# A change to a kernel

A Trainium2 kernel in raw Bass. Each change is traced through the code before it is run; then its result is given, and at the end why.

## The inputs

From the reference program:

~~~python
kernel_name = 'mk_lm_tower_d1_tok_ids1024_r4_bd1f98'
~~~

The reference program's inputs, by name, type and shape:

~~~text
x: int32 [32, 128]
L0_tok_emb0: float32 [5000, 256]
L0_tok_emb1: float32 [5000, 64]
L0_tok_emb2: float32 [40000, 16]
L0_tok_emb3: float32 [217735, 4]
L0_tok_proj0: float32 [256, 256]
L0_tok_proj1: float32 [256, 64]
L0_tok_proj2: float32 [256, 16]
L0_tok_proj3: float32 [256, 4]
L0_attn_W_kqv: float32 [256, 768]
L0_attn_b_kqv: float32 [768]
L0_attn_W_proj: float32 [256, 256]
L0_attn_b_proj: float32 [256]
L0_attn_slopes: float32 [16]
L0_ffn_gate_weight: float32 [32, 256]
L0_ffn_gate_up_proj: float32 [32, 384, 256]
L0_ffn_down_proj: float32 [32, 256, 192]
~~~

## The kernel

This version passes the check below. Parts that the changes do not touch are left out, as marked.

~~~python
import concourse.bass as bass
from concourse import mybir
from contextlib import ExitStack
def kernel_body(
    nc: bass.Bass,
    tokens: bass.AP,
    emb0: bass.AP,
    emb1: bass.AP,
    emb2: bass.AP,
    emb3: bass.AP,
    proj0: bass.AP,
    proj1: bass.AP,
    proj2: bass.AP,
    proj3: bass.AP,
    w_kqv: bass.AP,
    b_kqv: bass.AP,
    w_proj: bass.AP,
    b_proj: bass.AP,
    slopes: bass.AP,
    gate_weight: bass.AP,
    gate_up_proj: bass.AP,
    down_proj: bass.AP,
    out: bass.AP,
):
    fp32, bf16, i32 = mybir.dt.float32, mybir.dt.bfloat16, mybir.dt.int32
    fp32r = mybir.dt.float32r
    ALU = mybir.AluOpType
    ACT = mybir.ActivationFunctionType
    AX = mybir.AxisListType
    P = 128
    NB, S = tokens.shape
    DM = emb0.shape[1]
    KC = DM // P
    NTOK = NB * S
    EMBS = [emb0, emb1, emb2, emb3]
    PROJS = [proj0, proj1, proj2, proj3]
    WIDTHS = [e.shape[1] for e in EMBS]
    STARTS = [sum(WIDTHS[:n]) for n in range(4)]
    FIRST_ID = [sum(e.shape[0] for e in EMBS[:n]) for n in range(4)]
    EW = sum(WIDTHS)
    ER = EW - KC * P
    H = slopes.shape[0]
    D = DM // H
    NC = 4
    HC = H // NC
    PAIRS = P // (2 * D)
    NE, F2, _ = gate_up_proj.shape
    F = F2 // 2
    F1 = F - P
    CAP = 256
    CC = CAP // P
    XW = DM + NE
    NEG = 1e30
    BIG = float(1 << 24)
    EPS = 1e-5
    QSCALE = -float(D) ** -0.5
    def head_of(c, j):
        return (j // 2) * 2 * PAIRS + 2 * c + j % 2
    xrow = nc.dram_tensor("xrow", (NTOK + CAP, XW), fp32).ap()
    counts_dram = nc.dram_tensor("counts_dram", (NB, NE, S), bf16).ap()
    ctx = ExitStack()
    with ctx:
        def sb(name, shape, dt=fp32):
            return ctx.enter_context(nc.sbuf_tensor(name, shape, dt))
        def pb(name, shape, dt=fp32):
            return ctx.enter_context(nc.psum_tensor(name, shape, dt))
        def sem(name):
            return ctx.enter_context(nc.semaphore(name))
# ... lines 69 to 156 left out
        before = sb("before", [NB, 2, CAP])
# ... lines 158 to 173 left out
        dn = sb("dn", [P, 2, KC, F])
        dnT = sb("dnT", [P, 2, 2, DM])
        silu_a = sb("silu_a", [P, CAP])
        silu_b = sb("silu_b", [F1, CAP])
        hT_a = sb("hT_a", [P, CAP])
        hT_b = sb("hT_b", [F1, CAP])
        eo = sb("eo", [P, 2, CC, DM])
        bank = [pb(f"bank{n}", [P, 512]) for n in range(8)]
# ... lines 182 to 196 left out
        guT_ps = bank[4:6]
        dnT_ps = bank[6]
        xgT_ps = bank[7]
        weights_in = sem("weights_in")
# ... lines 201 to 250 left out
        rs2_ready = sem("rs2_ready")
        ln2_ready = sem("ln2_ready")
        ln2T_done = sem("ln2T_done")
        ln2T_copied = sem("ln2T_copied")
        logit_done = sem("logit_done")
        logit_copied = sem("logit_copied")
        top8_ready = sem("top8_ready")
        nmax_ready = sem("nmax_ready")
        rest_ready = sem("rest_ready")
        mask_ready = sem("mask_ready")
        seen_ready = sem("seen_ready")
        ex_ready = sem("ex_ready")
        exm_ready = sem("exm_ready")
        rsum_ready = sem("rsum_ready")
        row_ready = sem("row_ready")
        cnt_done = sem("cnt_done")
        cnt_copied = sem("cnt_copied")
        h1_out = [sem(f"h1_out{n}") for n in range(2)]
        row_out = [sem(f"row_out{n}") for n in range(2)]
        cnt_out = [sem(f"cnt_out{n}") for n in range(2)]
        cum_in = sem("cum_in")
        cum_clear = sem("cum_clear")
        slots_ready = sem("slots_ready")
        before_ready = sem("before_ready")
        onehot_ready = sem("onehot_ready")
        rows_done = sem("rows_done")
        count_ready = sem("count_ready")
        row_a = sem("row_a")
        row_b = sem("row_b")
        row_c = sem("row_c")
        rows_ready = sem("rows_ready")
        gidx_copied = sem("gidx_copied")
        sidx_copied = sem("sidx_copied")
        xg_in = [sem(f"xg_in{n}") for n in range(2)]
        gu_in = [sem(f"gu_in{n}") for n in range(2)]
        dn_in = [sem(f"dn_in{n}") for n in range(2)]
        guT_done = sem("guT_done")
        dnT_done = sem("dnT_done")
        wT_copied_act = sem("wT_copied_act")
        wT_copied_dve = sem("wT_copied_dve")
        xgT_done = sem("xgT_done")
        guT_rounded = sem("guT_rounded")
        xgT_rounded = sem("xgT_rounded")
        xgT_copied = sem("xgT_copied")
        wcol_ready = sem("wcol_ready")
        gate_done = sem("gate_done")
        silu_ready = sem("silu_ready")
        hT_ready = sem("hT_ready")
        eo_done = sem("eo_done")
        eo_ready = sem("eo_ready")
        added = [sem(f"added{n}") for n in range(2)]
        block = ctx.enter_context(nc.Block())
        AHEAD, BEHIND = 3, 3
        FULL_LO, FULL_HI = BEHIND + 3, NB - AHEAD - 1
        def steps(eng, step):
            for i in range(-AHEAD, FULL_LO):
                step(i, i % 2, lambda lag, i=i: 0 <= i + lag < NB)
            with eng.Fori(FULL_LO // 2, FULL_HI // 2) as t:
                for par in range(2):
                    step(2 * t + par, par, lambda lag: True)
            for i in range(FULL_HI, NB + BEHIND):
                step(i, i % 2, lambda lag, i=i: 0 <= i + lag < NB)
        def known(v):
            return isinstance(v, int)
        def wait(eng, s, v):
            if not known(v) or v > 0:
                eng.wait_ge(s, v)
        @block.sync
        def _(sp):
            sp.dma_start(ids_rows[:], tokens).then_inc(ids_in, 16)
            for n in range(4):
                sp.dma_start(proj_rows[:, :, STARTS[n]:STARTS[n] + WIDTHS[n]],
                             PROJS[n].rearrange("(c p) d -> p c d", p=P)).then_inc(small_in, 16)
            sp.dma_start(gate_rows[:], gate_weight).then_inc(small_in, 16)
            sp.dma_start(bias_rows[:], b_kqv.rearrange("(c p) -> c p", p=P)).then_inc(small_in, 16)
            sp.dma_start(slopes_b[:], slopes.partition_broadcast(P)).then_inc(small_in, 16)
            sp.dma_start(wkqv[:], w_kqv.rearrange("(c p) n -> p c n", p=P)).then_inc(weights_in, 16)
            sp.dma_start(wproj[:], w_proj.rearrange("(c p) n -> p c n", p=P)).then_inc(weights_in, 16)
            sp.dma_start(vbias[:], b_kqv[2 * DM:3 * DM].partition_broadcast(P)).then_inc(weights_in, 16)
            sp.dma_start(pbias[:], b_proj.partition_broadcast(P)).then_inc(weights_in, 16)
            sp.wait_ge(zeros_ready, 1)
            sp.dma_start(xrow[NTOK:NTOK + CAP, :].rearrange("(c p) w -> p c w", p=P), zeros[:]).then_inc(spare_out, 16)
            sp.dma_start(out[NTOK:NTOK + CAP, :].rearrange("(c p) w -> p c w", p=P),
                         zeros[:, :, 0:DM]).then_inc(spare_out, 16)
            def load(e, p, t):
                if not (known(e) and e < 2):
                    wait(sp, guT_done, e - 1)
                    wait(sp, dnT_done, e - 1)
                rows = gate_up_proj[bass.ds(e, 1), :, :].rearrange("e (a f) h -> f (e a) h", a=2)
                sp.dma_start(gu[:, p, 0:3:2, :], rows[0:P, :, :]).then_inc(gu_in[p], 16)
                for a in range(2):
                    sp.dma_start(gu[a * F1:(a + 1) * F1, p, 1, :], rows[P:F, a, :]).then_inc(gu_in[p], 16)
                sp.dma_start(dn[:, p, :, :], down_proj[bass.ds(e, 1), :, :].rearrange("e (c p) f -> p (e c) f", p=P)
                             ).then_inc(dn_in[p], 16)
            load(0, 0, 0)
            load(1, 1, 0)
            def step(i, par, has):
                if has(-3):
                    b, p = i - 3, 1 - par
                    wait(sp, row_ready, b + 1)
                    sp.dma_start(xrow[bass.ds(b * S, S), :], xr[:, p, :]).then_inc(row_out[p], 16)
                if has(-1):
                    b, p = i - 1, 1 - par
                    wait(sp, h1_ready, b + 1)
                    sp.dma_start(out[bass.ds(b * S, S), :], h1[:, p, :]).then_inc(h1_out[p], 16)
                if has(-3):
                    b, p = i - 3, 1 - par
                    wait(sp, cnt_copied, b + 1)
                    sp.dma_start(counts_dram[bass.ds(b, 1), :, :].rearrange("b e s -> e (b s)"),
                                 cnt[:, p, :]).then_inc(cnt_out[p], 16)
            steps(sp, step)
            for n in range(2):
                sp.wait_ge(cnt_out[n], 16 * NB // 2)
            sp.dma_start(cum[:], counts_dram).then_inc(cum_in, 16)
            sp.dma_start(cum_p[1:NB, :, :], counts_dram[0:NB - 1, :, :]).then_inc(cum_in, 16)
            with sp.Fori(1, NE // 2) as t:
                for p in range(2):
                    load(2 * t + p, p, t)
            for n in range(2):
                sp.wait_ge(added[n], 16 * CC * NE // 2)
        @block.gpsimd
        def _(pool):
# ... lines 373 to 385 left out
            def prepare_gather(b, p, t):
                wait(pool, embT_done, b - 1)
                wait(pool, gathered[p], 64 * t)
                nc.gpsimd.tensor_copy(idx[:, p, :], ids_all[:, bass.ds(b, 1), :].rearrange("p b n -> p (b n)")
                                      ).then_inc(idx_copied, 1)
                nc.gpsimd.memset(emb[:, p, :], 0.0).then_inc(emb_clear, 1)
                wait(pool, emb_clear, b + 1)
                wait(pool, idx_copied, b + 1)
            def gather(p):
                for n in range(4):
                    nc.gpsimd.indirect_dma_start(
                        out=emb[:, p, STARTS[n]:STARTS[n] + WIDTHS[n]], out_offset=None, in_=EMBS[n],
                        in_offset=bass.IndirectOffsetOnAxis(ap=idx[:, p, n:n + 1], axis=0),
                        bounds_check=EMBS[n].shape[0] - 1, oob_is_err=False).then_inc(gathered[p], 16)
            def step(i, par, has, t):
                if has(3):
# ... lines 402 to 424 left out
            for i in range(-AHEAD, FULL_LO):
                if i == 0:
                    pool.wait_ge(weights_in, 64)
                step(i, i % 2, lambda lag, i=i: 0 <= i + lag < NB, lambda lag, i=i: (i + lag) // 2)
            with pool.Fori(FULL_LO // 2, FULL_HI // 2) as t:
                for par in range(2):
                    step(2 * t + par, par, lambda lag: True, lambda lag: t + (par + lag) // 2)
            for i in range(FULL_HI, NB + BEHIND):
                step(i, i % 2, lambda lag, i=i: 0 <= i + lag < NB, lambda lag, i=i: (i + lag) // 2)
# ... lines 434 to 437 left out
            def fetch(e, p, t):
                wait(pool, rows_ready, e + 1)
                wait(pool, xg_in[p], 16 * CC * t)
                wait(pool, xgT_done, e - 1)
# ... lines 442 to 446 left out
                for c in range(CC):
                    nc.gpsimd.indirect_dma_start(
                        out=xg[:, p, c, :], out_offset=None, in_=xrow,
                        in_offset=bass.IndirectOffsetOnAxis(ap=gidx[:, p, c:c + 1], axis=0),
                        bounds_check=NTOK + CAP - 1, oob_is_err=False).then_inc(xg_in[p], 16)
            def add(e, p, t):
                if known(e) and e == 0:
                    pass
                else:
                    wait(pool, added[1 - p], 16 * CC * (t + p))
                nc.gpsimd.tensor_copy(sidx[:, p, :], rows_all[:, bass.ds(e, 1), :].rearrange("p e c -> p (e c)")
# ... lines 458 to 461 left out
                for c in range(CC):
                    nc.gpsimd.indirect_dma_start(
                        out=out, out_offset=bass.IndirectOffsetOnAxis(ap=sidx[:, p, c:c + 1], axis=0),
                        in_=eo[:, p, c, :], in_offset=None, bounds_check=NTOK + CAP - 1, oob_is_err=True,
                        compute_op=ALU.add).then_inc(added[p], 16)
            fetch(0, 0, 0)
            fetch(1, 1, 0)
            for p in range(2):
                fetch(2 + p, p, 1)
                add(p, p, 0)
            with pool.Fori(1, NE // 2 - 1) as t:
                for p in range(2):
                    fetch(2 * t + 2 + p, p, t + 1)
# ... lines 475 to 478 left out
        def _(act):
            def exps(i, p, c):
                wait(act, min_ready, NC * i + c + 1)
                for j in range(HC):
                    last = nc.scalar.activation(sc[:, p, c, j, :], sc[:, p, c, j, :], ACT.Exp,
                                                bias=mn[:, p, c, j:j + 1], scale=-1.0)
                last.then_inc(prob_ready, 1)
            def probT_copy(i, c):
                wait(act, probT_done, NC * i + c + 1)
                wait(act, pv_done, NC * i + c - 1)
                nc.scalar.copy(pT[:, c % 2, :, :], probT_ps[c % 2][:].rearrange("p (j s) -> p j s", j=HC)
                               ).then_inc(probT_copied, 1)
            def step(i, par, has):
                if has(2):
                    b, p = i + 2, par
                    wait(act, embT_done, b + 1)
                    nc.scalar.copy(embT[:, p, 0:KC * P], embT_ps[:, 0:KC * P])
                    nc.scalar.copy(embT[0:ER, p, KC * P:], embT_ps[0:ER, KC * P:(KC + 1) * P]).then_inc(embT_copied, 1)
                if has(0):
                    exps(i, par, 0)
                if has(-3):
                    b, p = i - 3, 1 - par
                    wait(act, nmax_ready, b + 1)
                    nc.scalar.activation(ex[:, p, :], logits[:, p, :], ACT.Exp, bias=nmax[:, p, :]).then_inc(ex_ready, 1)
                if has(2):
                    b = i + 2
                    wait(act, h_done, b + 1)
                    nc.scalar.copy(h_all[:, bass.ds(b, 1), :].rearrange("p b n -> p (b n)"), h_ps).then_inc(h_copied, 1)
                if has(0):
                    exps(i, par, 1)
                if has(1):
                    b, p = i + 1, 1 - par
                    wait(act, ln1T_done, b + 1)
                    nc.scalar.copy(ln1T[:, p, :], ln1T_ps).then_inc(ln1T_copied, 1)
                if has(0):
                    probT_copy(i, 0)
                if has(0):
                    exps(i, par, 2)
                if has(-1):
                    b, p = i - 1, 1 - par
                    wait(act, yT_done, b + 1)
                    nc.scalar.copy(yT[:, p, :], yT_ps).then_inc(yT_copied, 1)
                if has(0):
                    probT_copy(i, 1)
                    exps(i, par, 3)
                    probT_copy(i, 2)
                if has(1):
                    b, p = i + 1, 1 - par
                    wait(act, qk_ready, b + 1)
                    nc.scalar.copy(q_hi[:, p, :, :], qT[:, p, :, :])
                    nc.scalar.copy(k_hi[:, p, :, :, :], kT[:, p, :, :, :]).then_inc(qk_hi_ready, 1)
                if has(-2):
                    b, p = i - 2, par
                    wait(act, ln2T_done, b + 1)
                    nc.scalar.copy(ln2T[:, p, :], ln2T_ps).then_inc(ln2T_copied, 1)
                if has(0):
                    probT_copy(i, 3)
            act.wait_ge(zeros_ready, 1)
            nc.scalar.copy(cum_p[0:1, :, :], zeros[0:1, 0, 0:S].unsqueeze(1).to_broadcast([1, NE, S])).then_inc(cum_clear, 1)
            steps(act, step)
            def weights(e, p):
                wait(act, guT_done, e + 1)
                for c in range(KC):
                    last = nc.scalar.copy(guT_hi[:, p, c, :], guT_ps[c][:, 0:F2])
                last.then_inc(guT_rounded, 1)
                wait(act, dnT_done, e + 1)
                nc.scalar.copy(dnT[:, p, 0, :], dnT_ps[:, 0:DM])
                nc.scalar.copy(dnT[0:F1, p, 1, :], dnT_ps[0:F1, DM:2 * DM]).then_inc(wT_copied_act, 1)
            def tokens(e, p):
                wait(act, xgT_done, e + 1)
                nc.scalar.copy(xgT_hi[:, p, :, :], xgT_ps[:].rearrange("p (c s) -> p c s", c=KC)).then_inc(xgT_rounded, 1)
            def silus(e):
                wait(act, gate_done, 3 * e + 2)
                wait(act, hT_ready, e)
                nc.scalar.activation(silu_a[:], gate_ps, ACT.Silu)
                nc.scalar.activation(silu_b[:], mixed_ps[0:F1, :], ACT.Silu).then_inc(silu_ready, 1)
            def weigh(e, p, t):
                wait(act, eo_done, e + 1)
                wait(act, wcol_ready, e + 1)
                wait(act, added[p], 16 * CC * t)
                for c in range(CC):
                    last = nc.scalar.activation(eo[:, p, c, :], eo_ps[:, c * DM:(c + 1) * DM], ACT.Copy,
                                                scale=wcol[:, p, c:c + 1])
                last.then_inc(eo_ready, 1)
            def expert(e, p, t, more):
                if more:
                    weights(e + 1, 1 - p)
                silus(e)
                if more:
                    tokens(e + 1, 1 - p)
                weigh(e, p, t)
            weights(0, 0)
            tokens(0, 0)
            for p in range(2):
                expert(p, p, 0, True)
            with act.Fori(1, NE // 2 - 1) as t:
                for p in range(2):
                    expert(2 * t + p, p, t, True)
            expert(NE - 2, 0, NE // 2 - 1, True)
            expert(NE - 1, 1, NE // 2 - 1, False)
        @block.vector
        def _(dve):
            v = nc.vector
            chain = [0]
            def link(ins):
                chain[0] += 1
                ins.then_inc(dve_step, 1)
                dve.wait_ge(dve_step, chain[0])
            dve.wait_ge(ids_in, 16)
            v.tensor_copy(ids_f[:], ids_rows[:]).then_inc(ids_float, 1)
            v.memset(zeros[:], 0.0).then_inc(zeros_ready, 1)
            v.memset(ones[:], 1.0)
            v.memset(seen[:, 1, :], 0.0)
            v.memset(vv[:, :, :, D:D + 1], 1.0)
            dve.wait_ge(pool_const, 1)
            v.tensor_copy(upper[:], upper_f[:])
            link(v.tensor_copy(rel[:], rel_i[:]))
            dve.wait_ge(setup_T, 1)
            link(v.tensor_copy(ids_t[:], bank[3][:, 0:NB]))
            for n in range(4):
                v.tensor_scalar(low[:, n, :], ids_t[:], float(FIRST_ID[n]), BIG, ALU.is_lt, ALU.mult)
                last = v.tensor_scalar(shifted[:, n, :], ids_t[:], -float(FIRST_ID[n]), None, ALU.add)
            link(last)
            v.tensor_tensor(ids_all[:].rearrange("p b n -> p n b"), low[:], shifted[:], ALU.add).then_inc(ids_ready, 1)
            v.tensor_scalar(later[:], rel[:], 0.0, NEG, ALU.is_gt, ALU.mult)
            link(v.tensor_scalar(part_b[:], part_i[:], D, None, ALU.bitwise_and))
            link(v.tensor_scalar(even[:], part_b[:], 0.0, None, ALU.is_equal))
            v.tensor_scalar(odd[:], even[:], -1.0, 1.0, ALU.mult, ALU.add)
            dve.wait_ge(small_in, 16 * 7)
            link(v.tensor_scalar(slopes_n[:], slopes_b[:], -1.0, None, ALU.mult))
            dve.wait_ge(setup_T, 2)
            v.tensor_copy(projT[:], bank[0][:].rearrange("p (c n) -> p c n", c=KC))
            v.tensor_copy(projT_r[:], bank[1][0:ER, 0:DM]).then_inc(proj_ready, 1)
            v.tensor_copy(gateT[:], bank[2][:, 0:KC * NE].rearrange("p (c n) -> p c n", c=KC))
            link(v.tensor_copy(bias_t[:], bank[2][:, 128:128 + 3 * KC]))
            v.tensor_scalar(qbias[:], bias_t[:, KC:2 * KC], QSCALE, None, ALU.mult)
            v.tensor_scalar(kbias_even[:], bias_t[:, 0:KC], even[:], None, ALU.mult)
            v.tensor_scalar(kbias_odd[:], bias_t[:, 0:KC], odd[:], None, ALU.mult)
# ... lines 617 to 623 left out
            def scores(i, p, c):
                n = NC * i + c
                wait(dve, score_done, n + 1)
                if c == 0:
                    wait(dve, pv_done, NC * (i - 1))
                v.tensor_tensor(sc[:, p, c, :, :], score_ps[c % 2][:].rearrange("p (j s) -> p j s", j=HC),
                                bias_neg[:, c, :, :], ALU.add).then_inc(score_read, 1)
            def minima(i, p, c):
                wait(dve, score_read, NC * i + c + 1)
                v.tensor_reduce(mn[:, p, c, :], sc[:, p, c, :, :], axis=AX.X, op=ALU.min).then_inc(min_ready, 1)
            def step(i, par, has, t):
                b0, p0 = i, par
# ... lines 636 to 718 left out
                    v.tensor_tensor(q_lo[:, p1, :, :], qT[:, p1, :, :], q_hi[:, p1, :, :], ALU.subtract).then_inc(q_lo_ready, 1)
                if has(-1):
                    wait(dve, h1_ready, m1 + 1)
                    v.bn_stats(st2[:, q1, :], h1[:, q1, :]).then_inc(st2_done, 1)
                    wait(dve, st2_done, m1 + 1)
                if has(2):
                    wait(dve, rs1_ready, b2 + 1)
                    wait(dve, ln1T_done, b2 - 1)
                    v.tensor_scalar(ln1[:, p2, :], h_all[:, bass.ds(b2, 1), :].rearrange("p b n -> p (b n)"),
                                    mv1[:, p2, 0:1], rs1[:, p2, :], ALU.subtract, ALU.mult).then_inc(ln1_ready, 1)
                if has(-1):
                    v.bn_aggr(mv2[:, q1, :], st2[:, q1, :]).then_inc(mv2_done, 1)
                    wait(dve, mv2_done, m1 + 1)
                    v.tensor_scalar(ve2[:, q1, :], mv2[:, q1, 1:2], EPS, None, ALU.add).then_inc(var2_ready, 1)
                if has(-2):
                    wait(dve, logit_done, m2 + 1)
                    v.tensor_copy(logits[:, q2, :], logit_ps).then_inc(logit_copied, 1)
                    wait(dve, logit_copied, m2 + 1)
                if has(-3):
                    wait(dve, cnt_done, m3 + 1)
                    wait(dve, cnt_out[q3], 16 * t(-3))
                    v.tensor_scalar(cnt[:, q3, :], cnt_ps, float(CAP), None, ALU.min).then_inc(cnt_copied, 1)
                if has(-1):
                    wait(dve, rs2_ready, m1 + 1)
                    wait(dve, row_out[q1], 16 * t(-1))
                    v.tensor_scalar(xr[:, q1, 0:DM], h1[:, q1, :], mv2[:, q1, 0:1], rs2[:, q1, :],
                                    ALU.subtract, ALU.mult).then_inc(ln2_ready, 1)
            for i in range(-AHEAD, FULL_LO):
                step(i, i % 2, lambda lag, i=i: 0 <= i + lag < NB, lambda lag, i=i: (i + lag) // 2)
            with dve.Fori(FULL_LO // 2, FULL_HI // 2) as t:
                for par in range(2):
                    step(2 * t + par, par, lambda lag: True, lambda lag: t + (par + lag) // 2)
            for i in range(FULL_HI, NB + BEHIND):
                step(i, i % 2, lambda lag, i=i: 0 <= i + lag < NB, lambda lag, i=i: (i + lag) // 2)
            def weights(e, p):
                wait(dve, guT_rounded, e + 1)
                for c in range(KC):
                    last = v.tensor_tensor(guT_lo[:, p, c, :], guT_ps[c][:, 0:F2], guT_hi[:, p, c, :], ALU.subtract)
                last.then_inc(wT_copied_dve, 1)
            v.tensor_copy(slot_row[:], slot_i[:])
            v.memset(seq_col[:, 1:2], 1.0)
            v.tensor_copy(seq_col[:, 0:1], seq_i[:])
            v.tensor_copy(slotp[:], slotp_i[:])
            v.tensor_scalar(spare[:], slotp_i[:], float(NTOK - P), None, ALU.add).then_inc(slots_ready, 1)
            dve.wait_ge(slots_ready, 1)
            weights(0, 0)
            dve.wait_ge(cum_in, 32)
            def spread(e, p):
                wait(dve, onehot_ready, e - 1)
                v.tensor_scalar(before[:, p, :], slot_row[:], cum_p[:, bass.ds(e, 1), S - 1:S].rearrange("b e s -> b (e s)"),
                                None, ALU.is_lt).then_inc(before_ready, 1)
                wait(dve, before_ready, e + 1)
                wait(dve, rows_done, e - 1)
                v.scalar_tensor_tensor(onehot[:, p, :], slot_row[:],
                                       cum[:, bass.ds(e, 1), S - 1:S].rearrange("b e s -> b (e s)"),
                                       before[:, p, :], ALU.is_lt, ALU.subtract).then_inc(onehot_ready, 1)
            def number(e, p):
                wait(dve, rows_done, e + 1)
                for c in range(CC):
                    v.tensor_scalar(le[:, p, c, :], cumrow_ps[:, c, :], slotp[:, c:c + 1], None, ALU.is_le, ALU.add,
                                    accum_out=nle[:, p, c:c + 1])
                v.tensor_tensor(t_a[:, p, :], base_ps[:, :, 1], spare[:], ALU.mult).then_inc(row_a, 1)
                wait(dve, row_a, e + 1)
                v.tensor_tensor(t_b[:, p, :], spare[:], t_a[:, p, :], ALU.subtract).then_inc(row_b, 1)
                v.tensor_tensor(t_c[:, p, :], base_ps[:, :, 0], nle[:, p, :], ALU.add).then_inc(row_c, 1)
                wait(dve, row_b, e + 1)
                wait(dve, row_c, e + 1)
                v.tensor_tensor(rows_all[:, bass.ds(e, 1), :].rearrange("p e c -> p (e c)"), t_b[:, p, :], t_c[:, p, :],
                                ALU.add).then_inc(rows_ready, 1)
            def take_weights(e, p, t):
                wait(dve, xg_in[p], 16 * CC * (t + 1))
                wait(dve, eo_ready, e - 1)
                v.tensor_copy(wcol[:, p, :], xg[:, p, :, bass.ds(e + DM, 1)].rearrange("p c o -> p (c o)")
                              ).then_inc(wcol_ready, 1)
            def gates(e):
                wait(dve, silu_ready, e + 1)
                wait(dve, gate_done, 3 * e + 3)
                wait(dve, eo_done, e)
                v.tensor_tensor(hT_a[:], silu_a[:], up_ps, ALU.mult)
                v.tensor_tensor(hT_b[:], silu_b[:], mixed_ps[F1:P, :], ALU.mult).then_inc(hT_ready, 1)
            def tokens_rest(e, p):
                wait(dve, xgT_rounded, e + 1)
                v.tensor_tensor(xgT_lo[:, p, :, :], xgT_ps[:].rearrange("p (c s) -> p c s", c=KC), xgT_hi[:, p, :, :],
                                ALU.subtract).then_inc(xgT_copied, 1)
            spread(0, 0)
            number(0, 0)
            spread(1, 1)
            number(1, 1)
            take_weights(0, 0, 0)
            tokens_rest(0, 0)
            spread(2, 0)
            def expert(e, p, t):
                if not known(e) or e + 2 < NE:
                    number(e + 2, p)
                if not known(e) or e + 1 < NE:
                    weights(e + 1, 1 - p)
                if not known(e) or e + 3 < NE:
                    spread(e + 3, 1 - p)
                gates(e)
                if not known(e) or e + 1 < NE:
                    take_weights(e + 1, 1 - p, t + p)
                    tokens_rest(e + 1, 1 - p)
            for e in range(2):
                expert(e, e % 2, e // 2)
            with dve.Fori(1, NE // 2 - 2) as t:
                for p in range(2):
                    expert(2 * t + p, p, t)
            for e in range(NE - 4, NE):
                expert(e, e % 2, e // 2)
        @block.tensor
        def _(pe):
            mm, tr = nc.tensor.matmul, nc.tensor.transpose
            pe.wait_ge(pool_const, 1)
            pe.wait_ge(ids_float, 1)
            tr(bank[3][:, 0:NB], ids_f[:], ident[0:NB, 0:NB]).then_inc(setup_T, 1)
            pe.wait_ge(small_in, 16 * 7)
            for c in range(KC):
                for r in range(KC):
                    tr(bank[0][:, c * DM + r * P:c * DM + (r + 1) * P], proj_rows[:, r, c * P:(c + 1) * P], ident[:])
            for r in range(KC):
                tr(bank[1][0:ER, r * P:(r + 1) * P], proj_rows[:, r, KC * P:EW], ident[:])
                tr(bank[2][:, r * NE:(r + 1) * NE], gate_rows[:, r * P:(r + 1) * P], ident[0:NE, 0:NE])
            tr(bank[2][:, 128:128 + 3 * KC], bias_rows[:], ident[0:3 * KC, 0:3 * KC]).then_inc(setup_T, 1)
            pe.wait_ge(proj_ready, 1)
            def transposed(dst, src, done):
                for c in range(KC):
                    last = tr(dst[:, c * P:(c + 1) * P], src[:, c * P:(c + 1) * P], ident[:])
                last.then_inc(done, 1)
            def score(i, p, c):
                n = NC * i + c
                if c == 0:
                    wait(pe, q_lo_ready, i + 1)
                    wait(pe, k_lo_ready, i + 1)
                wait(pe, score_read, n - 1)
                if c == 1:
                    wait(pe, v_ready, i + 1)
                rows = slice(2 * D * c, 2 * D * (c + 1))
                parts = ((q_hi, k_hi), (q_lo, k_hi), (q_hi, k_lo))
                for r in range(KC):
                    for n, (q, k) in enumerate(parts):
                        last = mm(score_ps[c % 2][:, r * 2 * S:(r + 1) * 2 * S], q[rows, p, r, :],
                                  k[rows, p, r, :, :].rearrange("p a s -> p (a s)"), start=(n == 0), stop=(n == len(parts) - 1))
                last.then_inc(score_done, 1)
            def probT(i, p, c):
                n = NC * i + c
                wait(pe, prob_ready, n + 1)
                wait(pe, probT_copied, n - 1)
                for j in range(HC):
                    last = tr(probT_ps[c % 2][:, j * S:(j + 1) * S], sc[:, p, c, j, :], ident[:])
                last.then_inc(probT_done, 1)
            def pv(i, p, c):
                if c == 0:
                    wait(pe, v_ready, i + 1)
                    wait(pe, y_ready, i)
                wait(pe, probT_copied, NC * i + c + 1)
                for j in range(HC):
                    n = head_of(c, j)
                    last = mm(y_ps[:, n, :], pT[:, c % 2, j, :], vv[:, p, n, :], start=True, stop=True)
                last.then_inc(pv_done, 1)
            def qk(i, par, n, w):
                b, p = i + 1, 1 - par
                if n == 0:
                    wait(pe, ln1T_copied, b + 1)
                    wait(pe, score_read, NC * b - 1)
                for r in range(KC):
                    o = (n * KC + r) * S
                    for c in range(KC):
                        last = mm(bank[0][:, o:o + S], w[:, c, r * P:(r + 1) * P],
                                  ln1T[:, p, c * P:(c + 1) * P], start=(c == 0), stop=(c == KC - 1))
                if n == 1:
                    last.then_inc(qk_done, 1)
            def step(i, par, has, t):
# ... lines 891 to 910 left out
                if has(2):
                    b, p = i + 2, par
                    wait(pe, embT_copied, b + 1)
                    for c in range(KC):
                        mm(h_ps, embT[:, p, c * P:(c + 1) * P], projT[:, c, :], start=(c == 0), stop=False)
                    mm(h_ps, embT[0:ER, p, KC * P:(KC + 1) * P], projT_r[:], start=False, stop=True).then_inc(h_done, 1)
                if has(-1):
                    pv(i - 1, 1 - par, 3)
# ... lines 919 to 931 left out
                if has(-1):
                    b, p = i - 1, 1 - par
                    wait(pe, y_ready, b + 1)
                    wait(pe, ln1T_copied, min(b + 3, NB) if known(b) else b + 3)
                    transposed(yT_ps, y[:, p, :], yT_done)
                if has(0):
# ... lines 938 to 954 left out
                if has(-2):
                    b, p = i - 2, par
                    wait(pe, ln2_ready, b + 1)
                    wait(pe, h_copied, NB if known(b) and b + 5 > NB else b + 5)
                    transposed(ln2T_ps, xr[:, p, 0:DM], ln2T_done)
                if has(0):
                    probT(i, par, 3)
                if has(-3):
                    b, p = i - 3, 1 - par
                    wait(pe, seen_ready, b + 1)
                    wait(pe, cnt_copied, b)
                    wait(pe, logit_copied, b + 1)
                    wait(pe, h1_ready, min(b + 3, NB) if known(b) else b + 3)
                    mm(cnt_ps, mask[:, p, :], upper[:], start=True, stop=False)
                    mm(cnt_ps, seen[:, 1 - p, :], ones[:], start=False, stop=True).then_inc(cnt_done, 1)
                if has(-2):
                    b, p = i - 2, par
                    wait(pe, ln2T_copied, b + 1)
                    wait(pe, logit_copied, b)
                    wait(pe, cnt_copied, b - 1)
                    wait(pe, h1_ready, min(b + 2, NB) if known(b) else b + 2)
                    for c in range(KC):
                        last = mm(logit_ps, ln2T[:, p, c * P:(c + 1) * P], gateT[:, c, :], start=(c == 0), stop=(c == KC - 1))
                    last.then_inc(logit_done, 1)
            for i in range(-AHEAD, FULL_LO):
                if i == -1:
                    pe.wait_ge(setup_ready, 1)
                step(i, i % 2, lambda lag, i=i: 0 <= i + lag < NB, lambda lag, i=i: (i + lag) // 2)
            with pe.Fori(FULL_LO // 2, FULL_HI // 2) as t:
                for par in range(2):
                    step(2 * t + par, par, lambda lag: True, lambda lag: t + (par + lag) // 2)
            for i in range(FULL_HI, NB + BEHIND):
                step(i, i % 2, lambda lag, i=i: 0 <= i + lag < NB, lambda lag, i=i: (i + lag) // 2)
            pe.wait_ge(cnt_copied, NB)
            def rows(e, p):
                wait(pe, onehot_ready, e + 1)
                wait(pe, rows_ready, e)
                wait(pe, hT_ready, e - 2)
                for c in range(CC):
                    mm(cumrow_ps[:, c, :], onehot[:, p, c * P:(c + 1) * P],
                       cum[:, bass.ds(e, 1), :].rearrange("b e s -> b (e s)"), start=True, stop=True)
                for c in range(CC):
                    last = mm(base_ps[:, c, :], onehot[:, p, c * P:(c + 1) * P], seq_col[:], start=True, stop=True)
                last.then_inc(rows_done, 1)
            def weightsT(e, p, t):
                wait(pe, gu_in[p], 48 * (t + 1))
                wait(pe, wT_copied_act, e)
                wait(pe, wT_copied_dve, e)
                for c in range(KC):
                    for m in range(F2 // P):
                        last = tr(guT_ps[c][:, m * P:(m + 1) * P], gu[:, p, m, c * P:(c + 1) * P], ident[:])
                last.then_inc(guT_done, 1)
                wait(pe, dn_in[p], 16 * (t + 1))
                for c in range(KC):
                    tr(dnT_ps[:, c * P:(c + 1) * P], dn[:, p, c, 0:P], ident[:])
                    last = tr(dnT_ps[0:F1, DM + c * P:DM + (c + 1) * P], dn[:, p, c, P:F], ident[:])
                last.then_inc(dnT_done, 1)
            def tokensT(e, p, t):
                wait(pe, xg_in[p], 16 * CC * (t + 1))
                wait(pe, xgT_copied, e)
                for k in range(KC):
                    for c in range(CC):
                        last = tr(xgT_ps[:, k * CAP + c * P:k * CAP + (c + 1) * P], xg[:, p, c, k * P:(k + 1) * P], ident[:])
                last.then_inc(xgT_done, 1)
            def gate_up(e, p):
                wait(pe, wT_copied_act, e + 1)
                wait(pe, wT_copied_dve, e + 1)
                wait(pe, xgT_copied, e + 1)
                wait(pe, hT_ready, e)
                wait(pe, rows_ready, min(e + 3, NE) if known(e) else e + 3)
                parts = [(w, x, k) for k in range(KC) for w, x in ((guT_hi, xgT_hi), (guT_lo, xgT_hi), (guT_hi, xgT_lo))]
                for m, dst in enumerate((gate_ps, mixed_ps, up_ps)):
                    for n, (w, x, k) in enumerate(parts):
                        last = mm(dst, w[:, p, k, m * P:(m + 1) * P], x[:, p, k, :], start=(n == 0), stop=(n == len(parts) - 1))
                    last.then_inc(gate_done, 1)
            def down(e, p):
                wait(pe, hT_ready, e + 1)
                wait(pe, eo_ready, e)
                for c in range(CC):
                    cs = slice(c * P, (c + 1) * P)
                    o = eo_ps[:, c * DM:(c + 1) * DM]
                    mm(o, hT_a[:, cs], dnT[:, p, 0, :], start=True, stop=False)
                    last = mm(o, hT_b[:, cs], dnT[0:F1, p, 1, :], start=False, stop=True)
                last.then_inc(eo_done, 1)
            weightsT(0, 0, 0)
            pe.wait_ge(cum_in, 32)
            rows(0, 0)
            rows(1, 1)
            tokensT(0, 0, 0)
            def expert(e, p, t):
                if not known(e) or e + 2 < NE:
                    rows(e + 2, p)
                if not known(e) or e + 1 < NE:
                    weightsT(e + 1, 1 - p, t + p)
                gate_up(e, p)
                if not known(e) or e + 1 < NE:
                    tokensT(e + 1, 1 - p, t + p)
                down(e, p)
            for e in range(2):
                expert(e, e % 2, e // 2)
            with pe.Fori(1, NE // 2 - 2) as t:
                for p in range(2):
                    expert(2 * t + p, p, t)
            for e in range(NE - 4, NE):
                expert(e, e % 2, e // 2)
_INS = ['x', 'L0_tok_emb0', 'L0_tok_emb1', 'L0_tok_emb2', 'L0_tok_emb3', 'L0_tok_proj0', 'L0_tok_proj1', 'L0_tok_proj2',
        'L0_tok_proj3', 'L0_attn_W_kqv', 'L0_attn_b_kqv', 'L0_attn_W_proj', 'L0_attn_b_proj', 'L0_attn_slopes',
        'L0_ffn_gate_weight', 'L0_ffn_gate_up_proj', 'L0_ffn_down_proj']
_SPARE = 256
def kernel(**inputs):
    import numpy as _np
    import concourse.bacc as _bacc
    from concourse import mybir as _mybir
    from concourse.bass_utils import run_bass_kernel_spmd as _run
    nc = _bacc.Bacc("TRN2", target_bir_lowering=False, num_devices=1)
    arrays, args = {}, []
    for name in _INS:
        a = _np.ascontiguousarray(inputs[name])
        arrays[f"in_{name}_dram"] = a
        args.append(nc.dram_tensor(f"in_{name}_dram", a.shape, _mybir.dt.from_np(a.dtype), kind="ExternalInput").ap())
    nb, s = inputs['x'].shape
    dm = inputs['L0_tok_emb0'].shape[1]
    args.append(nc.dram_tensor("out_0_dram", (nb * s + _SPARE, dm), _mybir.dt.float32, kind="ExternalOutput").ap())
    kernel_body(nc, *args)
    r = _run(nc, [arrays], core_ids=[0])
    return r.results[0]["out_0_dram"][0:nb * s].reshape(nb, s, dm)
~~~

## The check

Each version is built for the chip and then run in the instruction-level simulator with its race detector on. The run must end, and the outputs must be finite and agree with the reference within bounds. A version can fail by a data race, a semaphore race, a deadlock, NaN or inf, wrong values, a read of memory that it has not written, or a refusal by the build. The simulator fills memory that was never written with NaN and refuses most reads of bytes that still belong to an earlier tile. The race detector takes semaphore waits and drains, with what follows from them, as order. Queue order serves between TensorE's matmuls and transposes, except in the row-tile case below; on another engine it does not order a compute instruction's write after an earlier compute instruction's read, whatever the distance. It also counts as data races, when nothing orders them, two engines on one PSUM bank and 32-partition quadrant, reads included; two matmuls from different row tiles of one tiling mode into one bank and quadrant; and two Pool instructions in which different Q7 cores both read or both write the same 16 partitions, the cores being counted from each operand's start partition. A wait on an engine's compute instruction covers its earlier compute instructions. Most reads of SBUF or PSUM bytes last written under another tensor's name are refused, padding included.

## Change 1, to the kernel above

~~~diff
--- before.py
+++ after.py
@@ -286,8 +286,8 @@
         dn_in = [sem(f"dn_in{n}") for n in range(2)]
         guT_done = sem("guT_done")
         dnT_done = sem("dnT_done")
-        wT_copied_act = sem("wT_copied_act")
-        wT_copied_dve = sem("wT_copied_dve")
+        guT_copied = sem("guT_copied")
+        dnT_copied = sem("dnT_copied")
         xgT_done = sem("xgT_done")
         guT_rounded = sem("guT_rounded")
         xgT_rounded = sem("xgT_rounded")
@@ -536,21 +536,23 @@
             act.wait_ge(zeros_ready, 1)
             nc.scalar.copy(cum_p[0:1, :, :], zeros[0:1, 0, 0:S].unsqueeze(1).to_broadcast([1, NE, S])).then_inc(cum_clear, 1)
             steps(act, step)
-            def weights(e, p):
+            def gate_up_weights(e, p):
                 wait(act, guT_done, e + 1)
                 for c in range(KC):
                     last = nc.scalar.copy(guT_hi[:, p, c, :], guT_ps[c][:, 0:F2])
                 last.then_inc(guT_rounded, 1)
+            def down_weights(e, p):
                 wait(act, dnT_done, e + 1)
                 nc.scalar.copy(dnT[:, p, 0, :], dnT_ps[:, 0:DM])
-                nc.scalar.copy(dnT[0:F1, p, 1, :], dnT_ps[0:F1, DM:2 * DM]).then_inc(wT_copied_act, 1)
+                nc.scalar.copy(dnT[0:F1, p, 1, :], dnT_ps[0:F1, DM:2 * DM]).then_inc(dnT_copied, 1)
             def tokens(e, p):
                 wait(act, xgT_done, e + 1)
                 nc.scalar.copy(xgT_hi[:, p, :, :], xgT_ps[:].rearrange("p (c s) -> p c s", c=KC)).then_inc(xgT_rounded, 1)
             def silus(e):
-                wait(act, gate_done, 3 * e + 2)
+                wait(act, gate_done, 3 * e + 1)
                 wait(act, hT_ready, e)
                 nc.scalar.activation(silu_a[:], gate_ps, ACT.Silu)
+                wait(act, gate_done, 3 * e + 2)
                 nc.scalar.activation(silu_b[:], mixed_ps[0:F1, :], ACT.Silu).then_inc(silu_ready, 1)
             def weigh(e, p, t):
                 wait(act, eo_done, e + 1)
@@ -560,22 +562,26 @@
                     last = nc.scalar.activation(eo[:, p, c, :], eo_ps[:, c * DM:(c + 1) * DM], ACT.Copy,
                                                 scale=wcol[:, p, c:c + 1])
                 last.then_inc(eo_ready, 1)
-            def expert(e, p, t, more):
-                if more:
-                    weights(e + 1, 1 - p)
+            def expert(e, p, t):
+                if not known(e) or e + 1 < NE:
+                    down_weights(e + 1, 1 - p)
                 silus(e)
-                if more:
+                if not known(e) or e + 1 < NE:
                     tokens(e + 1, 1 - p)
+                if not known(e) or e + 2 < NE:
+                    gate_up_weights(e + 2, p)
                 weigh(e, p, t)
-            weights(0, 0)
+            gate_up_weights(0, 0)
+            down_weights(0, 0)
+            gate_up_weights(1, 1)
             tokens(0, 0)
-            for p in range(2):
-                expert(p, p, 0, True)
-            with act.Fori(1, NE // 2 - 1) as t:
+            for e in range(2):
+                expert(e, e % 2, e // 2)
+            with act.Fori(1, NE // 2 - 2) as t:
                 for p in range(2):
-                    expert(2 * t + p, p, t, True)
-            expert(NE - 2, 0, NE // 2 - 1, True)
-            expert(NE - 1, 1, NE // 2 - 1, False)
+                    expert(2 * t + p, p, t)
+            for e in range(NE - 4, NE):
+                expert(e, e % 2, e // 2)
         @block.vector
         def _(dve):
             v = nc.vector
@@ -754,7 +760,7 @@
                 wait(dve, guT_rounded, e + 1)
                 for c in range(KC):
                     last = v.tensor_tensor(guT_lo[:, p, c, :], guT_ps[c][:, 0:F2], guT_hi[:, p, c, :], ALU.subtract)
-                last.then_inc(wT_copied_dve, 1)
+                last.then_inc(guT_copied, 1)
             v.tensor_copy(slot_row[:], slot_i[:])
             v.memset(seq_col[:, 1:2], 1.0)
             v.tensor_copy(seq_col[:, 0:1], seq_i[:])
@@ -762,6 +768,7 @@
             v.tensor_scalar(spare[:], slotp_i[:], float(NTOK - P), None, ALU.add).then_inc(slots_ready, 1)
             dve.wait_ge(slots_ready, 1)
             weights(0, 0)
+            weights(1, 1)
             dve.wait_ge(cum_in, 32)
             def spread(e, p):
                 wait(dve, onehot_ready, e - 1)
@@ -804,20 +811,22 @@
             number(0, 0)
             spread(1, 1)
             number(1, 1)
+            spread(2, 0)
+            number(2, 0)
+            spread(3, 1)
             take_weights(0, 0, 0)
             tokens_rest(0, 0)
-            spread(2, 0)
             def expert(e, p, t):
-                if not known(e) or e + 2 < NE:
-                    number(e + 2, p)
-                if not known(e) or e + 1 < NE:
-                    weights(e + 1, 1 - p)
-                if not known(e) or e + 3 < NE:
-                    spread(e + 3, 1 - p)
                 gates(e)
                 if not known(e) or e + 1 < NE:
                     take_weights(e + 1, 1 - p, t + p)
                     tokens_rest(e + 1, 1 - p)
+                if not known(e) or e + 3 < NE:
+                    number(e + 3, 1 - p)
+                if not known(e) or e + 2 < NE:
+                    weights(e + 2, p)
+                if not known(e) or e + 4 < NE:
+                    spread(e + 4, p)
             for e in range(2):
                 expert(e, e % 2, e // 2)
             with dve.Fori(1, NE // 2 - 2) as t:
@@ -996,15 +1005,16 @@
                 for c in range(CC):
                     last = mm(base_ps[:, c, :], onehot[:, p, c * P:(c + 1) * P], seq_col[:], start=True, stop=True)
                 last.then_inc(rows_done, 1)
-            def weightsT(e, p, t):
+            def gate_upT(e, p, t):
                 wait(pe, gu_in[p], 48 * (t + 1))
-                wait(pe, wT_copied_act, e)
-                wait(pe, wT_copied_dve, e)
+                wait(pe, guT_copied, e)
                 for c in range(KC):
                     for m in range(F2 // P):
                         last = tr(guT_ps[c][:, m * P:(m + 1) * P], gu[:, p, m, c * P:(c + 1) * P], ident[:])
                 last.then_inc(guT_done, 1)
+            def downT(e, p, t):
                 wait(pe, dn_in[p], 16 * (t + 1))
+                wait(pe, dnT_copied, e)
                 for c in range(KC):
                     tr(dnT_ps[:, c * P:(c + 1) * P], dn[:, p, c, 0:P], ident[:])
                     last = tr(dnT_ps[0:F1, DM + c * P:DM + (c + 1) * P], dn[:, p, c, P:F], ident[:])
@@ -1017,17 +1027,18 @@
                         last = tr(xgT_ps[:, k * CAP + c * P:k * CAP + (c + 1) * P], xg[:, p, c, k * P:(k + 1) * P], ident[:])
                 last.then_inc(xgT_done, 1)
             def gate_up(e, p):
-                wait(pe, wT_copied_act, e + 1)
-                wait(pe, wT_copied_dve, e + 1)
+                wait(pe, guT_copied, e + 1)
                 wait(pe, xgT_copied, e + 1)
                 wait(pe, hT_ready, e)
-                wait(pe, rows_ready, min(e + 3, NE) if known(e) else e + 3)
                 parts = [(w, x, k) for k in range(KC) for w, x in ((guT_hi, xgT_hi), (guT_lo, xgT_hi), (guT_hi, xgT_lo))]
                 for m, dst in enumerate((gate_ps, mixed_ps, up_ps)):
+                    if m == 1:
+                        wait(pe, rows_ready, min(e + 3, NE) if known(e) else e + 3)
                     for n, (w, x, k) in enumerate(parts):
                         last = mm(dst, w[:, p, k, m * P:(m + 1) * P], x[:, p, k, :], start=(n == 0), stop=(n == len(parts) - 1))
                     last.then_inc(gate_done, 1)
             def down(e, p):
+                wait(pe, dnT_copied, e + 1)
                 wait(pe, hT_ready, e + 1)
                 wait(pe, eo_ready, e)
                 for c in range(CC):
@@ -1036,19 +1047,23 @@
                     mm(o, hT_a[:, cs], dnT[:, p, 0, :], start=True, stop=False)
                     last = mm(o, hT_b[:, cs], dnT[0:F1, p, 1, :], start=False, stop=True)
                 last.then_inc(eo_done, 1)
-            weightsT(0, 0, 0)
+            gate_upT(0, 0, 0)
+            downT(0, 0, 0)
+            gate_upT(1, 1, 0)
             pe.wait_ge(cum_in, 32)
-            rows(0, 0)
-            rows(1, 1)
+            for e in range(3):
+                rows(e, e % 2)
             tokensT(0, 0, 0)
             def expert(e, p, t):
-                if not known(e) or e + 2 < NE:
-                    rows(e + 2, p)
                 if not known(e) or e + 1 < NE:
-                    weightsT(e + 1, 1 - p, t + p)
+                    downT(e + 1, 1 - p, t + p)
                 gate_up(e, p)
                 if not known(e) or e + 1 < NE:
                     tokensT(e + 1, 1 - p, t + p)
+                if not known(e) or e + 2 < NE:
+                    gate_upT(e + 2, p, t + 1)
+                if not known(e) or e + 3 < NE:
+                    rows(e + 3, 1 - p)
                 down(e, p)
             for e in range(2):
                 expert(e, e % 2, e // 2)
~~~

### Trace

1. The diff, in order.
 - Semaphores: `wT_copied_act` and `wT_copied_dve` become `dnT_copied` and `guT_copied`.
 - ACT: `weights` splits into `gate_up_weights` (banks 4, 5 to `guT_hi`) and `down_weights` (bank 6 to `dnT`). The first runs two experts ahead.
 - ACT `silus`: `silu_a` starts at `gate_done` 3e+1 and `silu_b` at 3e+2. The loop becomes `Fori(1, NE // 2 - 2)` with four tail experts.
 - DVE: `weights(1, 1)`, `number(2, 0)` and `spread(3, 1)` join the prologue. `expert` becomes gates(e), take_weights(e+1), tokens_rest(e+1), number(e+3), weights(e+2), spread(e+4).
 - PE: `weightsT` splits into `gate_upT` and `downT`. The `rows_ready` wait moves to m == 1. `down` gains `dnT_copied`, and rows run three ahead.

2. Counts of the renamed semaphores. `guT_copied` gets 1 per DVE `weights`, and `dnT_copied` gets 1 per ACT `down_weights`. `gate_upT(0)` waits for nothing there, `gate_upT(1)` for 1, and `gate_upT(e+2)` for e+2, which means weights(e+1) is done. `downT(e+1)` waits for `dnT_copied` e+1, which is down_weights(e). DVE `weights` waits for `guT_rounded`, so `guT_copied` also covers ACT's reads of banks 4 and 5. Both banks are free when rewritten.

3. Could `gate_up_weights(e+2, p)` overwrite `guT_hi[p]` while gate_up(e) still reads it? It waits for `guT_done` e+3. On PE, gate_upT(e+2) follows gate_up(e), and the Trainium skill's TensorE page says matmuls complete in program order. For e=0, `guT_done` 3 implies gate_up(0) is finished. `guT_lo[p]` follows through `guT_rounded` e+3. For `dnT[1-p]`, down_weights(e+1) waits for `dnT_done` e+2, and downT(e+1) stands after down(e-1). Both close.

4. Input slots. `gate_upT(e+2, p, t+1)` waits for 48(t+2). For e=0 that is 96 on gu_in[0], which is load(0) plus load(2). load(2) needs `guT_done` 1 and `dnT_done` 1, both from the prologue. load(3) needs 2 and 2, and downT(1) opens expert(0). `dn_in[1-p]` uses 16(t+p+1), which is right. Each next load waits for the transposes that consumed the previous count, so counts of two loads do not mix.

5. Deadlock in the prologue. PE does gate_upT(0), downT(0), gate_upT(1), `cum_in`, rows(0..2), tokensT(0). ACT and DVE serve weights 0 and 1 before anything needs `cum_in`. rows(2) needs `onehot_ready` 3 and `rows_ready` 2, and DVE has done number(1) and spread(2) by then. number(2) gets `rows_done` 3, and spread(3) needs `rows_done` 2. take_weights(0) needs fetch(0), which needs `rows_ready` 1. No cycle.

6. Steady state.
 - PE expert(e) needs `rows_ready` e+3 at m == 1. number(e+2) ran in DVE expert(e-1), or in the prologue for e=0.
 - rows(e+3) needs `onehot_ready` e+4 from spread(e+3), also one expert back, and `hT_ready` e+1 from gates(e).
 - gates(e) needs all three gate groups, silus(e) and `eo_done` e, and all of them precede PE's rows(e+3).
 - take_weights(e+1) needs `eo_ready` e, which weigh(e-1) provides.
 - weigh(e-1) follows gate_up_weights(e+1), served by PE expert(e-1).
 - number(e+3) then gets `rows_done` e+4 before PE's down(e).
 
 No edge points back.

7. The tail. Loops cover e = 2..NE-5, where e+4 is at most NE-1. In the last four, the guards stop spread at NE-5, rows and number at NE-4, gate_upT at NE-3 and downT at NE-2. `min(e + 3, NE)` matches the final `rows_ready` NE.

8. DVE scratch. number(e+2) rewrites `t_b[p]` and `t_c[p]`, which the final add of number(e) read. It waits for `rows_done` e+3, and rows(e+2) waited for `rows_ready` e+2. `before` and `onehot` are held by `onehot_ready` e-1 and `rows_done` e-1. These close.

9. PSUM sharing. Does the rows bank coincide with gate's? The assignments of `gate_ps`, `mixed_ps`, `up_ps`, `cumrow_ps` and `base_ps` are in left-out lines. Writing gate for e+1 may now overlap number(e+3) on DVE, and `silu_a` may overlap mixed matmuls. That needs `gate_ps` in a bank apart from mixed and from the row numbers. Four banks remain: eo fills one, since CC*DM is 512 fp32, and one each for gate, mixed and up fits. rows then shares with mixed or up, which agrees with a wait at m == 1. rows(e+3) itself waits for gates(e), which covers `silu_b` through `silu_ready`.

10. First gate_up(0), m=0, without the `rows_ready` wait. `xgT_copied` 1 comes after DVE's phase one and, through `xgT_rounded`, after ACT's. Old readers of that bank are finished. number(0..2) also precede tokens_rest(0) on DVE, so even for e=0 row readers are done. The question of step 9 arises only from e=1.

11. `xg` reuse. DVE take_weights(e) reads `xg[p]`, and fetch(e+2) rewrites it. Printed waits are `rows_ready` e+3, the earlier `xg_in`, and `xgT_done` e+1. Before, number(2) stood after take_weights(0), so `rows_ready` 3 covered the read. Now number(2, 0) precedes take_weights(0, 0, 0), so fetch(2) is not ordered after that read by the printed lines. fetch(3) is safe, because number(3) follows take_weights(1). Five lines of `fetch` are left out after the `xgT_done` wait. A gidx copy and its wait take about three, so there is room for a `wcol_ready` wait, but it is not shown. This is a possible race, undecided on the page.

12. `xgT_hi[1-p]` and `hT_a`: tokens(e+1) follows tokensT(e+1), which follows gate_up(e) on PE. gates(e) waits for `eo_done` e. silus(e) waits for `hT_ready` e before overwriting `silu_a` and `silu_b`. All close. `down` reads `dnT` after `dnT_copied` e+1.

13. Weighing. Counts, slots and loop bounds close, and no cycle exists. Two exposures rest on unseen lines: the gate bank (step 9) and the guard of `xg[0]` at fetch(2) (step 11). The riskiest visible new access is `guT_hi[p]` written two experts ahead, closed by `wait(act, guT_done, e + 1)` with PE order. A pass is the likelier forecast, with a data race as the alternative.

Verdict before the run: it passes the check (chance of passing: 77 in 100).

### Result

The version passed the check.

## Why change 1 passed

A near version deadlocked:

~~~text
DeadlockException: Deadlock detected!
simulate(): machine quiescent with 16 timeline(s) still parked — deadlock:
  core 0 I-1481: parked on SemWait { wait: SyncWait { sync_type: semaphore, id: 198, ant_name: Some("xgT_done"), wait_mode: sem_ge_imm, wait_value: Some(1), wait_reg: None }, receive_overhead_ns: 8 }
  core 0 I-2720: parked on SemWait { wait: SyncWait { sync_type: semaphore, id: 200, ant_name: Some("xgT_rounded"), wait_mode: sem_ge_imm, wait_value: Some(1), wait_reg: None }, receive_overhead_ns: 7 }
[cut]
~~~

From that version to this one:

~~~diff
--- before.py
+++ after.py
@@ -812,9 +812,9 @@
             spread(1, 1)
             number(1, 1)
-            take_weights(0, 0, 0)
-            tokens_rest(0, 0)
             spread(2, 0)
             number(2, 0)
             spread(3, 1)
+            take_weights(0, 0, 0)
+            tokens_rest(0, 0)
             def expert(e, p, t):
                 gates(e)
~~~

The place that could most easily break is the prologue. PE issues `for e in range(3): rows(e, e % 2)` before `tokensT(0, 0, 0)`. `rows(2)` waits for `onehot_ready` 3, which only `spread(2, 0)` supplies on DVE.

In the near version `take_weights(0, 0, 0)` and `tokens_rest(0, 0)` stood before `spread(2, 0)`. That closes a cycle:
- `tokens_rest(0)` waits for `xgT_rounded` 1.
- ACT `tokens(0)` waits for `xgT_done` 1.
- `tokensT(0)` sits behind `rows(2)` on PE.
- `rows(2)` waits for `spread(2)`, queued behind `tokens_rest(0)` on DVE.

The message shows two of these waits, I-1481 on `xgT_done` 1 and I-2720 on `xgT_rounded` 1. PE's wait on `onehot_ready` is likely in the cut part.

The passing version issues `spread(2, 0)`, `number(2, 0)` and `spread(3, 1)` first. `onehot_ready` 3 and `rows_done` 3 then arrive without `tokens_rest(0)`, and PE reaches `tokensT(0)`. Before change 1, PE issued only `rows(0)` and `rows(1)` ahead of `tokensT(0)`, so the same DVE order was harmless there.

The deciding rule comes from the code and the message: each engine meets its waits in program order, so one engine's prologue must not hold an increment behind a wait that depends on it.

The trace in hindsight. The forecast was right. Step 5 decided it: `rows(2)` needs `onehot_ready` 3 and "DVE has done number(1) and spread(2) by then". It did not follow the return path from `tokens_rest(0)` through `xgT_rounded` and `xgT_done`, which makes that order necessary. 

Step 9 guessed the bank layout from left-out assignments. Step 11 left open whether `fetch(2)` is ordered after `take_weights(0)`; its recount holds, since `rows_ready` 3 no longer covers that read, and the left-out lines of `fetch` decide it. The pass shows no reported race at either place, without showing which unseen line or bank assignment orders it, and settles neither for the chip.

To carry over. When one engine's prologue is deepened by another expert's work, trace each new wait there to its producer, and check that the producing engine issues it before any wait that depends on the first engine's later instructions.
